# A change to a kernel

A Trainium2 kernel in raw Bass. Each change is traced through the code before it is run; then its result is given, and at the end why.

## The inputs

The reference program's inputs, by name, type and shape:

~~~text
x: float32 [8, 512, 256]
ctx_1024: float32 [8, 64, 256]
condB_tau: float32 [8]
fside_BxS2_0: float32 [8, 64]
condB_pt: float32 [8]
_lenS2: int32 [8]
L0_xcond_Wq: float32 [256, 256]
L0_xcond_bq: float32 [256]
L0_xcond_Wk: float32 [256, 256]
L0_xcond_bk: float32 [256]
L0_xcond_Wv: float32 [256, 256]
L0_xcond_bv: float32 [256]
L0_xcond_Wo: float32 [256, 256]
L0_xcond_bo: float32 [256]
L0_ffn_gate_w: float32 [256, 8]
L0_ffn_w1: float32 [8, 256, 512]
L0_ffn_b1: float32 [8, 512]
L0_ffn_ln1_g: float32 [8, 512]
L0_ffn_ln1_b: float32 [8, 512]
L0_ffn_w2: float32 [8, 512, 256]
L0_ffn_b2: float32 [8, 256]
L0_ffn_ln_g: float32 [256]
L0_ffn_ln_b: float32 [256]
L1_xcond_Wq: float32 [256, 256]
L1_xcond_bq: float32 [256]
L1_xcond_Wk: float32 [256, 256]
L1_xcond_bk: float32 [256]
L1_xcond_Wv: float32 [256, 256]
L1_xcond_bv: float32 [256]
L1_xcond_Wo: float32 [256, 256]
L1_xcond_bo: float32 [256]
L1_ffn_W1: float32 [256, 1024]
L1_ffn_b1: float32 [1024]
L1_ffn_quantum_phases: float32 [1024]
L1_ffn_quantum_weights_real: float32 [1024]
L1_ffn_quantum_weights_imag: float32 [1024]
L1_ffn_W2: float32 [1024, 256]
L1_ffn_b2: float32 [256]
L2_xcond_W_a: float32 [256, 256]
L2_xcond_W_c: float32 [256, 512]
L2_ffn_router_w: float32 [8, 256]
L2_ffn_w1: float32 [8, 1024, 256]
L2_ffn_b1: float32 [8, 1024]
L2_ffn_w2: float32 [8, 256, 1024]
L2_ffn_b2: float32 [8, 256]
L3_xcond_Wq: float32 [256, 256]
L3_xcond_bq: float32 [256]
L3_xcond_Wk: float32 [256, 256]
L3_xcond_bk: float32 [256]
L3_xcond_Wv: float32 [256, 256]
L3_xcond_bv: float32 [256]
L3_xcond_Wo: float32 [256, 256]
L3_xcond_bo: float32 [256]
L3_ffn_w_gate: float32 [1024, 256]
L3_ffn_w_up: float32 [1024, 256]
L3_ffn_w_down: float32 [256, 1024]
~~~

## The kernel

This version passes the check below. Parts that the changes do not touch are left out, as marked.

~~~python
from contextlib import ExitStack
import numpy as np
import concourse.bass as bass
from concourse import mybir
F32 = mybir.dt.float32
BF16 = mybir.dt.bfloat16
I32 = mybir.dt.int32
U32 = mybir.dt.uint32
ALU = mybir.AluOpType
ACT = mybir.ActivationFunctionType
AX = mybir.AxisListType
P = 128
NB, SEQ, D = 8, 512, 256
TPB = SEQ // P
NT = NB * TPB
DC = D // P
S = 64
# ... lines 18 to 22 left out
DSPLIT = 3
VW = DK + 1
E, TOPK = 8, 2
F0, F1, F2, F3 = 512, 1024, 1024, 1024
NTILES = TOPK * NT + E - 1
EPS = 1e-5
MAGIC = 1.5 * 2.0 ** 23
TWO_PI = 2.0 * np.pi
# ... lines 31 to 38 left out
C_PART = C_J + NTILES
C_HI = C_PART + 1
C_I = C_HI + TOPK * NT
C_SPARE = C_I + P
C_N = C_SPARE + NTILES
def constants():
# ... lines 45 to 56 left out
    c[:, C_HI:C_HI + TOPK * NT] = 1 + np.arange(TOPK * NT)
    c[:, C_I:C_I + P] = p
    c[:, C_SPARE:C_SPARE + NTILES] = P * (1 + TOPK * NT + np.arange(NTILES)) + p[:, None]
# ... lines 60 to 78 left out
class Core:
    def __init__(self, nc, ctx, a):
# ... lines 81 to 104 left out
        self.ys = nc.dram_tensor("rows_out", [(1 + TOPK * NT + NTILES) * P, D], F32, kind="Internal").ap()
        self.src, self.dst = (sb(n, [P, NTILES], U32) for n in ("src", "dst"))
        self.wt = [sb(f"wt{j}", [P, NT]) for j in range(TOPK)]
# ... lines 108 to 174 left out
class Norm:
    def __init__(self, k, sem, name, shift=None):
        self.k, self.shift = k, shift
        self.taken, self.chain, self.var, self.done = (sem(name + n) for n in ("_st", "_ch", "_var", "_rstd"))
# ... lines 179 to 191 left out
    def root(self, pool, b):
        k, tiles = self.k, bass.ds(b * TPB, TPB)
        pool.wait_ge(self.var, b + 1)
        pool.tensor_scalar(k.var[:, tiles], k.var[:, tiles], EPS, None, ALU.add).then_inc(self.chain, 1)
        if self.shift is not None:
            pool.tensor_scalar(k.less[:, tiles], k.mean[:, tiles], -1.0, None, ALU.mult).then_inc(self.less, 1)
        pool.wait_ge(self.chain, b + 1)
        pool.tensor_tensor(k.rstd[:, tiles], k.var[:, tiles], k.half[:, tiles], ALU.pow).then_inc(self.done, 1)
        if self.shift is not None:
            pool.wait_ge(self.less, b + 1)
            pool.wait_ge(self.done, b + 1)
            pool.tensor_tensor(self.shift[:, tiles], k.less[:, tiles], k.rstd[:, tiles], ALU.mult).then_inc(self.centred, 1)
class LoopNorm(Norm):
# ... lines 205 to 220 left out
    def root(self, pool, b):
        k, tiles = self.k, bass.ds(b * TPB, TPB)
        pool.wait_ge(self.var, b + 1)
        pool.tensor_tensor(k.rstd[:, tiles], k.lnt[:, 2, tiles], k.half[:, tiles], ALU.pow).then_inc(self.done, 1)
class Arrival:
    def __init__(self, k, sb, sem, nm, shift):
        self.k = k
        self.got = [[sb(f"{nm}g{j}_{r}", [P, TPB, D]) for r in range(2)] for j in range(TOPK)]
        self.y_in = [sem(f"{nm}y_in{r}") for r in range(2)]
        self.scaled, self.part, self.whole = (sem(nm + c) for c in ("scaled", "part", "whole"))
# ... lines 231 to 236 left out
    def fetch(self, sp, b):
        wait_pos(sp, self.whole, (b - 1) * TPB)
        for j in range(TOPK):
            sp.dma_start(self.got[j][b % 2][:, :, :], expert_rows(self.k, j, b)).then_inc(self.y_in[b % 2], 16)
    def add(self, dve, b):
        k = self.k
        for n in range(b * TPB, (b + 1) * TPB):
            self.landed(dve, n)
            for j, added in enumerate((self.part, self.whole)):
# ... lines 246 to 248 left out
    def scale_first(self, act, n):
        k, got = self.k, self.rows(0, n)
        self.landed(act, n)
        act.activation(got, got, ACT.Copy, scale=k.wt[0][:, n:n + 1]).then_inc(self.scaled, 1)
    def add_first(self, pool, n):
        k = self.k
        pool.wait_ge(self.scaled, n - 2 * TPB + 1)
        pool.tensor_tensor(k.xt(n), k.xt(n), self.rows(0, n), ALU.add).then_inc(self.part, 1)
    def add_second(self, dve, n):
        k = self.k
        self.landed(dve, n)
        dve.wait_ge(self.part, n + 1)
# ... lines 261 to 275 left out
def attention(nc, k, L):
# ... lines 277 to 281 left out
    with ctx:
# ... lines 283 to 300 left out
        val_b, sum_b = ps(nm + "val", [P, DC * 2 * P]), ps(nm + "sum", [P, DC * 2 * P])
        out_b, pr_b = ps(nm + "out", [P, 512]), ps(nm + "pr", [P, 512])
        last_b = [out_b, sc_b[0], sc_b[1]]
        rows = lambda c: tr_b[c].rearrange("p s q -> p (s q)")
        k.att_loads += ATT_LOADS
        cx_in = [sem(f"{nm}cx_in{b}") for b in range(NB)]
        va_zero, va_init, bq_done = sem(nm + "va_zero"), sem(nm + "va_init"), sem(nm + "bq_done")
        z_done, xb_done = sem(nm + "z_done"), sem(nm + "xb_done")
        filled, drained, k_done, v_done = (sem(nm + c) for c in ("filled", "drained", "k_done", "v_done"))
        s_ps, s_max, s_sub = (sem(nm + c) for c in ("s_ps", "s_max", "s_sub"))
        t_ps, t_evac, o_ps, o_ln, o_rec, o_norm = (
            sem(nm + c) for c in ("t_ps", "t_evac", "o_ps", "o_ln", "o_rec", "o_norm"))
        y_ps, x_added = sem(nm + "y_ps"), sem(nm + "x_added")
        split, d_in = sem(nm + "split"), sem(nm + "d_in")
        loading, k.loading = k.loading, False
        arrival = Arrival(k, sb, sem, nm + "ar_", shift) if k.arriving == 2 else None
        normed = NormedArrival(k, sb, sem, nm + "ar_", shift) if k.arriving == 0 else None
        k.arriving = None
        coming = arrival or normed
        in_norm = coming.norm if coming else Norm(k, sem, nm + "in", shift) if loading else None
        centred = in_norm.centred if in_norm else sem(nm + "centred")
        router = RouterFront(k, sb, sem, nm + "r_", L, 2) if L == 0 else None
        late_ps, late_copied = sem(nm + "late_ps"), sem(nm + "late_copied")
        out_norm = Norm(k, sem, nm + "out", k.shift if router else None)
        lag = 1 if router else 2
        ternary = k.ternary if L == 3 else None
        if ternary:
            ternary.signals(sem, nm + "f3_")
        if loading:
            rest = sb(nm + "rest", [P, NB * S])
            part = [sb(f"{nm}part{j}", [P, NB * S], BF16) for j in range(DSPLIT)]
        FILLS, KV, ZT, Q = 5, 1, 2, 4
        DRAINS = 4
        with nc.Block() as block:
            @block.sync
            def _(sp):
# ... lines 337 to 350 stand in the diff
                        router.store(sp, r)
                    router.all_stored(sp)
            @block.gpsimd
            def _(pool):
                for s in range(2):
                    pool.memset(va[s][:, :, :, :], 0.0).then_inc(va_zero, 1)
                pool.memset(of[:, :, :], 0.0).then_inc(va_zero, 1)
                pool.wait_ge(va_zero, 3)
                for j in range(2):
                    pool.memset(of[j * S:(j + 1) * S, j, :], 1.0).then_inc(va_init, 1)
                pool.wait_ge(va_init, 2)
                if ternary:
                    ternary.constants(pool)
                def add_bias(b):
# ... lines 365 to 383 stand in the diff
                for b in range(NB):
                    if arrival:
                        if b + 1 < NB:
                            add_bias(b + 1)
                        if b + 3 < NB:
# ... lines 389 to 420 stand in the diff
                    if arrival and b + 3 < NB:
                        for t in range(2, TPB):
                            arrival.add_first(pool, (b + 3) * TPB + t)
                    if not coming and b + 1 < NB:
                        add_bias(b + 1)
                    if router:
                        if b == 0:
                            pool.wait_ge(router.post_in, 16)
                        if b > 2:
                            router.add_post(pool, b - 3)
                if router:
                    for r in range(NB - 3, AHEAD):
                        router.add_post(pool, r)
                for b in range(NB - lag, NB):
                    out_norm.root(pool, b)
            @block.tensor
            def _(pe):
                def turn(b, c):
                    if c == 0:
                        pe.wait_ge(z_done, b + 1)
                        pe.wait_ge(k_done, b + 1)
                        pe.wait_ge(v_done, b + 1)
                    else:
                        pe.wait_ge(drained, DRAINS * b + 1)
                    for i in range(TPB):
                        mm = pe.transpose(pr_b[:, i * P:(i + 1) * P], z[:, i, c * P:(c + 1) * P], k.ident)
                    mm.then_inc(filled, 1)
                def queries(b, c):
                    pe.wait_ge(drained, DRAINS * b + 2 + c)
                    for kk in range(DC):
                        mm = pe.matmul(pr_b[:, :], w["q"][:, kk, c * P:(c + 1) * P], zT[:, kk, :],
                                       start=(kk == 0), stop=(kk == DC - 1))
                    mm.then_inc(filled, 1)
                def keys_values(b):
                    pe.wait_ge(cx_in[b], 16)
# ... lines 456 to 506 left out
                def step(b, s):
                    for t in range(TPB):
# ... lines 509 to 511 left out
                        elif b + 1 < NB:
# ... lines 513 to 521 left out
                        elif t == 3 and router:
# ... lines 523 to 536 left out
                        elif b > 0:
# ... lines 538 to 572 left out
            def _(act):
                def normalise(b):
                    act.wait_ge(centred, b + 1)
                    wait_pos(act, filled, FILLS * (b - 1) + ZT + 1)
                    for t in range(TPB):
                        n = b * TPB + t
                        o = act.activation(z[:, t, :], k.xt(n), ACT.Identity, bias=shift[:, n:n + 1],
                                           scale=k.rstd[:, n:n + 1])
                    o.then_inc(z_done, 1)
                def drain_turn(b, c):
                    act.wait_ge(filled, FILLS * b + ZT + c)
                    act.activation(zT[:, c, :], pr_b[:, :], ACT.Copy).then_inc(drained, 1)
                def delta_rows(b, s):
                    act.activation(dl[s][:, :], k.delta[:, b * S:(b + 1) * S], ACT.Copy)
                def drain_queries(b, s, c):
                    act.wait_ge(filled, FILLS * b + Q + c)
                    act.activation(qT[s][:, c, :], pr_b[:, :], ACT.Identity, bias=bqt[:, c, b:b + 1],
                                   scale=k.tau[:, b:b + 1]).then_inc(drained, 1)
                def reciprocals(pair):
                    act.wait_ge(o_ps, pair + 1)
                    act.activation(rec[:, :], sum_b[:, :], ACT.Ln).then_inc(o_ln, 1)
                    act.wait_ge(o_ln, pair + 1)
                    act.activation(rec[:, :], rec[:, :], ACT.Exp, scale=-1.0).then_inc(o_rec, 1)
                def step(b, s):
                    more = b + 1 < NB
                    for t in range(TPB):
                        n = b * TPB + t
                        if t == 1 and more:
                            drain_turn(b + 1, 1)
                        if t == 2:
                            reciprocals(2 * b)
                            if more:
                                delta_rows(b + 1, 1 - s)
                                drain_queries(b + 1, 1 - s, 1)
                        for g in range(GROUPS):
                            act.wait_ge(t_ps, 2 * n + g + 1)
                            act.activation(pT[t // 2][:, g * SLOTS:(g + 1) * SLOTS, t % 2, :], tr_b[g][:, :, :],
                                           ACT.Exp).then_inc(t_evac, 1)
                        if t == 0:
                            if b > 0:
                                reciprocals(2 * b - 1)
                            if more:
                                drain_turn(b + 1, 0)
                        if t == 1 and more:
                            drain_queries(b + 1, 1 - s, 0)
                        if arrival and b + 3 < NB and t in (1, 2):
                            for i in range(2):
# ... lines 620 to 634 stand in the diff
                        if normed and t == 3 and b + 5 < NB:
                            normed.scale(act, 0, b + 5)
                        if router and n >= 2 * TPB - 1:
                            router.normalise(act, n - 2 * TPB + 1, out_norm.centred)
                        if ternary and b > 4 and t == 1:
                            for i in (0, 1):
                                ternary.round_weights(act, 2 * (b - 5) + i)
                if loading:
                    act.dma_start(rest[:, :], a["delta"].partition_broadcast(P)).then_inc(d_in, 16)
                act.preload_act_table_set("natural_log_exp_and_others")
                if normed:
                    normed.normalise_sum(act, 0)
                normalise(0)
                for c in range(DC):
                    drain_turn(0, c)
                if normed:
                    normed.normalise_sum(act, 1)
                else:
                    normalise(1)
                act.wait_ge(bq_done, 2 if loading else 1)
                if loading:
                    act.wait_ge(split, 7 + DSPLIT - 1)
                delta_rows(0, 0)
# ... lines 658 to 668 stand in the diff
                for b in range(NB):
                    step(b, b % 2)
                reciprocals(2 * NB - 1)
                if ternary:
                    ternary.round_rows(act)
                if router:
                    first = (AHEAD - 1) * TPB
                    for m in range(first + 1, first + TPB):
                        router.normalise(act, m, out_norm.centred)
                    act.wait_ge(late_ps, 1)
                    act.activation(router.zT[(AHEAD - 1) % 2][:, :, P:3 * P].rearrange("p c (t q) -> p t c q", t=2),
                                   rows(0).rearrange("p (t c q) -> p t c q", t=2, c=DC), ACT.Copy).then_inc(late_copied, 1)
                    act.wait_ge(late_ps, 2)
                    act.activation(router.zT[(AHEAD - 1) % 2][:, :, 3 * P:4 * P],
                                   rows(1)[:, 0:D].rearrange("p (c q) -> p c q", c=DC), ACT.Copy).then_inc(late_copied, 1)
            @block.vector
            def _(dve):
                def centre():
                    dve.scalar_tensor_tensor(shift[:, :], k.mean[:, :], -1.0, k.rstd[:, :],
                                             ALU.mult, ALU.mult).then_inc(centred, NB)
                def statistics(b):
                    dve.wait_ge(k.x_in[b], 16)
                    for t in range(TPB):
                        in_norm.statistics(dve, b * TPB + t)
                    in_norm.moments(dve, b)
                def drain_keys(b, s):
                    dve.wait_ge(filled, FILLS * b + KV)
                    for c in range(DC):
                        v = dve.scalar_tensor_tensor(
                            kb[s][:, c * GW:(c + 1) * GW].rearrange("p (h l) -> p h l", h=HPG),
                            pr_b[:, None, c * S:(c + 1) * S].to_broadcast([P, HPG, S]), bk[:, c:c + 1],
                            k.cst[:, C_HM:C_HM + HPG, None].to_broadcast([P, HPG, S]), ALU.add, ALU.mult)
                    v.then_inc(k_done, 1)
                def drain_values(b, s):
                    dve.wait_ge(filled, FILLS * b + KV)
                    wait_pos(dve, o_ps, 2 * (b - 1))
                    for j in range(2):
                        h = slice(j * S, (j + 1) * S)
                        v = dve.tensor_tensor(
                            va[s][h, :, j, :],
                            pr_b[h, P:2 * P].rearrange("p (c e) -> p c e", c=H // 2),
                            bv[h, :].rearrange("p (c j e) -> p c j e", c=H // 2, j=2)[:, :, j, :], ALU.add)
                    v.then_inc(v_done, 1)
# ... lines 712 to 721 left out
                def scale(pair, u):
                    dve.wait_ge(o_rec, pair + 1)
                    dve.tensor_tensor(oT[u][:, :, :, :].rearrange("p c t q -> p (c t q)"), val_b[:, :], rec[:, :],
                                      ALU.mult).then_inc(o_norm, 1)
# ... lines 726 to 740 left out
                def split_delta():
# ... lines 742 to 744 left out
                    dve.wait_ge(d_in, 16)
                    then(1, dve.tensor_scalar(rest[:, :], rest[:, :], DK ** -0.5, None, ALU.mult))
                    then(2, dve.tensor_copy(part[0][:, :], rest[:, :]))
                    then(3, dve.tensor_tensor(rest[:, :], rest[:, :], part[0][:, :], ALU.subtract))
                    then(4, dve.tensor_copy(part[1][:, :], rest[:, :]))
                    then(5, dve.tensor_tensor(rest[:, :], rest[:, :], part[1][:, :], ALU.subtract))
                    then(6, dve.tensor_copy(part[2][:, :], rest[:, :]))
                    then(7, dve.tensor_scalar(k.delta[:, :], part[0][:, :], k.cst[:, C_SPLIT:C_SPLIT + 1], None, ALU.mult))
                    for j in range(1, DSPLIT):
                        then(7 + j, dve.scalar_tensor_tensor(k.delta[:, :], part[j][:, :],
                                                             k.cst[:, C_SPLIT + j:C_SPLIT + j + 1], k.delta[:, :],
                                                             ALU.mult, ALU.add))
                def step(b, s):
                    more = b + 1 < NB
                    for t in range(TPB):
                        n = b * TPB + t
                        if router and t == 0 and b > 3:
                            take_logits(b - 4)
                        if t == 0 and more:
                            drain_values(b + 1, 1 - s)
                        if t < TPB - 1 or more:
                            softmax(n + 1, t + 1)
                        if t == 0 and b > 0:
                            scale(2 * b - 1, 1)
                        if t == 2:
                            scale(2 * b, 0)
                        if t == 3 and b + 2 < NB:
                            drain_keys(b + 2, s)
                        if t == 3:
                            dve.wait_ge(xb_done, b + 1)
                        if t == 3 or b > 0:
                            residual(n - 3)
                        if arrival and b + 2 < NB and t == 0:
                            for i in range(TPB):
                                arrival.add_second(dve, (b + 2) * TPB + i)
# ... lines 780 to 792 stand in the diff
                        if loading and b + 2 < NB and t == 1:
                            statistics(b + 2)
                        if t == 3 - lag and b >= lag:
                            out_norm.moments(dve, b - lag)
                        if ternary and t == 1:
                            for i in (0, 1):
                                if 0 < b < 4:
                                    ternary.sum_half(dve, 2 * (b - 1) + i)
                                if 3 < b < 7:
                                    ternary.clip_weights(dve, 2 * (b - 4) + i)
                        if ternary and n == NT - TPB - 1:
                            ternary.normalise(dve, out_norm.done)
                        if ternary and n == NT - 1:
                            ternary.scales(dve)
                if loading:
                    statistics(0)
                    dve.wait_ge(k.small_in, 32)
                    dve.tensor_scalar(k.tau[:, :], k.tau[:, :], DK ** -0.5, None, ALU.mult).then_inc(bq_done, 1)
                    dve.wait_ge(bq_done, 1)
                dve.wait_ge(k.att_in, 16 * k.att_loads)
                for c in range(DC):
                    v = dve.tensor_scalar(bqt[:, c, :], k.tau[:, :], bq[:, c:c + 1], None, ALU.mult)
                v.then_inc(bq_done, 1)
                dve.wait_ge(va_zero, 2)
                if arrival:
                    arrival.add(dve, 0)
                    arrival.statistics(dve, 0)
                if normed:
                    normed.sum_alone(dve, 0)
# ... lines 822 to 835 stand in the diff
                if loading:
                    statistics(1)
                    split_delta()
                if arrival:
                    arrival.add(dve, 1)
                    arrival.statistics(dve, 1)
                softmax(0, 0)
                drain_keys(1, 1)
                for b in range(NB):
                    step(b, b % 2)
                if router:
                    take_logits(NB - 4)
                else:
                    out_norm.moments(dve, NB - 2)
                scale(2 * NB - 1, 1)
                for t in range(1, TPB):
                    residual(NT - TPB + t, last_b[t - 1])
                    if router and t == 1:
                        take_logits(NB - 3)
                out_norm.moments(dve, NB - 1)
                if router:
                    take_logits(AHEAD - 1)
def dispatch(nc, k, L):
    ctx, sb, ps, sem = scoped(k)
    nm = f"r{L}_"
    NJ = TOPK * NT // CHUNKS
    EARLY = AHEAD * TPB
    with ctx:
        gate = k.gate
        if L == 0:
            post_b, post_in = sb(nm + "post_b", [P, D]), sem(nm + "post_in")
        work = sb(nm + "work", [P, 4 * DC * SEQ])
        taken = [0]
        def late(width, dtype=F32):
            words = -(-width // (2 if dtype == BF16 else 1))
            at, taken[0] = taken[0], taken[0] + words
            assert taken[0] <= 3 * DC * SEQ
            part = work[:, at:at + words]
            return part.bitcast(BF16) if dtype == BF16 else part
# ... lines 875 to 880 left out
        hot, prod = (old[c].rearrange("p (j t e) -> p j t e", j=TOPK, t=NT) for c in "vo")
# ... lines 882 to 884 left out
        slot16, tile16 = (sb(nm + n, [P, TOPK * NT], BF16) for n in ("slot16", "tile16"))
        top = [sb(f"{nm}top{j}", [P, NT]) for j in range(TOPK)]
        gap, den = sb(nm + "gap", [P, NT]), sb(nm + "den", [P, NT])
        rank, turn_of, tile_of = (sb(nm + n, [P, TOPK * NT]) for n in ("rank", "turn", "tile"))
# ... lines 889 to 902 left out
        with nc.Block() as block:
# ... lines 904 to 947 left out
            def _(act):
# ... lines 949 to 952 left out
                for t in range(TPB):
                    n = EARLY + t
                    act.activation(z[:, t * D:(t + 1) * D], k.xt(n), ACT.Identity, bias=k.shift[:, n:n + 1],
                                   scale=k.rstd[:, n:n + 1]).then_inc(z_done, 1)
# ... lines 957 to 961 left out
                for c in range(CHUNKS):
                    s = c % 2
                    act.wait_ge(hot_done, c + 1)
                    for i in range(NJ // 2):
                        act.activation(names[s][:, i, 0, :], at_tile[s][:, i, :], ACT.Copy, scale=1.0 + c * NJ + i)
                    act.activation(names[s][:, :, 1, :], at_tile[s][:, :, :], ACT.Copy,
                                   scale=k.cst[:, C_PART:C_PART + 1]).then_inc(lo_done, 1)
# ... lines 969 to 982 left out
            def _(dve):
# ... lines 984 to 988 left out
                def select(tiles):
                    src = lgt[:, tiles, :]
                    bc = lambda t: t.to_broadcast([P, tiles.stop - tiles.start, E])
                    for j in range(TOPK):
# ... lines 993 to 1032 left out
                then(dve.tensor_tensor(both(prod), both(hot), pp[:, None, 0:NT * E].to_broadcast([P, TOPK, NT * E]), ALU.mult))
# ... lines 1034 to 1049 left out
                then(dve.tensor_tensor(each(prod), each(hot), start[:, None, :].to_broadcast([P, TOPK * NT, E]), ALU.mult))
# ... lines 1051 to 1090 left out
def experts(nc, k, L):
# ... lines 1092 to 1098 left out
    with ctx:
# ... lines 1100 to 1116 left out
        y_b = ps(nm + "py", [P, 512])
# ... lines 1118 to 1125 left out
        with nc.Block() as block:
# ... lines 1127 to 1172 left out
            def _(act):
# ... lines 1174 to 1177 left out
                def step(j, s, first, more):
                    e = act.value_load(k.owner[0:1, bass.ds(j, 1)], min_val=0, max_val=E - 1)
                    act.wait_ge(hT_ps, j + 1)
                    for f in range(FC):
                        col = bass.ds(e * FC + f, 1)
                        g = act.activation(hT[s][:, f, :], hT_b[:, f, :], ACT.Gelu, bias=bt[:, col],
                                           scale=gt[:, col] if norm else 1.0)
# ... lines 1185 to 1229 left out
            def _(pool):
                def root(j):
                    pool.wait_ge(var, j + 1)
                    pool.tensor_tensor(rs[j % 2][:, :], ve[j % 2][:, :], k.half[:, 0:1], ALU.pow).then_inc(rsq, 1)
                for j in range(A + 1):
                    fetch_rows(pool, k, j, xin, xT_ps)
                for j in range(A):
                    root(j)
                fetch_rows(pool, k, A + 1, xin, xT_ps)
                for j in range(NTILES):
# ... lines 1240 to 1243 left out
                    if j + A < NTILES:
                        root(j + A)
# ... lines 1246 to 1375 left out
class RouterFront:
# ... lines 1377 to 1396 left out
    def normalise(self, act, m, centred):
        k, r, t = self.k, m // TPB, m % TPB
        if t == 0:
            act.wait_ge(centred, r + 1)
            if r > 1:
                act.wait_ge(self.copied, TPB * (r - 1))
                act.wait_ge(self.stored[r % 2], 16 * (r // 2))
        act.activation(self.z[r % 2][:, t, :], k.xt(m), ACT.Identity, bias=k.shift[:, m:m + 1],
                       scale=k.rstd[:, m:m + 1]).then_inc(self.z_done, 1)
# ... lines 1406 to 1430 left out
class NormedArrival:
    def __init__(self, k, sb, sem, nm, shift):
        self.k = k
        part = lambda i: k.w2[:, i * (TPB * D):(i + 1) * (TPB * D)].rearrange("p (t d) -> p t d", t=TPB)
        self.u = [part(r) for r in range(R)]
        self.y = [[part(R + R * j + r) for r in range(R)] for j in range(TOPK)]
        self.g = sb(nm + "g", [P, D])
        self.u_shift = sb(nm + "u_shift", [P, NT])
        self.rows_in = [sem(f"{nm}rows_in{r}") for r in range(R)]
        self.g_in, self.scaled, self.part, self.summed, self.u_done, self.u_scaled, self.x_done = (
            sem(nm + c) for c in ("g_in", "scaled", "part", "summed", "u_done", "u_scaled", "x_done"))
        self.u_norm = Norm(k, sem, nm + "u", self.u_shift)
        self.norm = Norm(k, sem, nm + "in", shift)
    def landed(self, eng, b):
        eng.wait_ge(self.rows_in[b % R], 48 * (b // R) + 48)
    def fetch(self, sp, b):
        wait_pos(sp, self.x_done, b - R + 1)
        at = P + b * SEQ
        src = self.k.zs[at:at + SEQ, :].rearrange("(t p) d -> p t d", p=P)
        sp.dma_start(self.u[b % R], src).then_inc(self.rows_in[b % R], 16)
        for j in range(TOPK):
            sp.dma_start(self.y[j][b % R], expert_rows(self.k, j, b)).then_inc(self.rows_in[b % R], 16)
        if b == 0:
            sp.dma_start(self.g[:, :], self.k.a["L0_ffn_ln_g"].partition_broadcast(P)).then_inc(self.g_in, 16)
    def sum_alone(self, dve, b):
        self.landed(dve, b)
        for j in range(TOPK):
            for t in range(TPB):
                n, at = b * TPB + t, self.u[b % R][:, t, :]
                done = self.part if j == 0 else self.summed
                if j:
                    dve.wait_ge(self.part, n + 1)
                dve.scalar_tensor_tensor(at, self.y[j][b % R][:, t, :], self.k.wt[j][:, n:n + 1], at,
                                         ALU.mult, ALU.add).then_inc(done, 1)
    def scale(self, act, j, b):
        self.landed(act, b)
        for t in range(TPB):
# ... lines 1468 to 1478 stand in the diff
    def sum_statistics(self, dve, b):
        for t in range(TPB):
            dve.wait_ge(self.summed, b * TPB + t + 1)
            self.u_norm.statistics(dve, b * TPB + t, self.u[b % R][:, t, :])
        self.u_norm.moments(dve, b)
    def normalise_sum(self, act, b):
        act.wait_ge(self.u_norm.centred, b + 1)
        for t in range(TPB):
            n, at = b * TPB + t, self.u[b % R][:, t, :]
            o = act.activation(at, at, ACT.Identity, bias=self.u_shift[:, n:n + 1], scale=self.k.rstd[:, n:n + 1])
        o.then_inc(self.u_done, 1)
    def gain(self, eng, b):
        u = self.u[b % R]
        eng.wait_ge(self.g_in, 16)
        eng.wait_ge(self.u_done, b + 1)
        eng.tensor_tensor(u, u, self.g[:, None, :].to_broadcast([P, TPB, D]), ALU.mult).then_inc(self.u_scaled, 1)
    def add_sum(self, eng, b):
        xs = self.k.x[:, b * (TPB * D):(b + 1) * (TPB * D)].rearrange("p (t d) -> p t d", t=TPB)
        eng.wait_ge(self.u_scaled, b + 1)
        eng.tensor_tensor(xs, xs, self.u[b % R], ALU.add).then_inc(self.x_done, 1)
    def statistics(self, dve, b):
        dve.wait_ge(self.x_done, b + 1)
        for t in range(TPB):
            self.norm.statistics(dve, b * TPB + t)
        self.norm.moments(dve, b)
def expert_rows(k, j, b):
    at = P + (j * NT + b * TPB) * P
    return k.ys[at:at + SEQ, :].rearrange("(t p) d -> p t d", p=P)
def load_expert_constants(eng, k, L):
    for t, (name, spread) in zip(k.expert_constants, (("b2", True), ("bt", False), ("b1", True), ("gt", False)
                                                      )[:4 if L == 0 else 2]):
        src = k.a[f"L{L}_ffn_{name}"]
        eng.dma_start(t[:, :], src.partition_broadcast(P) if spread else src).then_inc(k.const_in, 16)
        k.consts += 16
def mixture(nc, k, L):
# ... lines 1514 to 1540 left out
def quantum_ffn(nc, k):
# ... lines 1542 to 1546 left out
    with ctx:
# ... lines 1548 to 1562 left out
        with nc.Block() as block:
# ... lines 1564 to 1567 left out
            def _(pool):
# ... lines 1569 to 1574 left out
                with pool.Fori(1, NB) as b:
                    bias(b)
                    norm.root(pool, b - 1)
                norm.root(pool, NB - 1)
            @block.vector
            def _(dve):
# ... lines 1581 to 1614 left out
                def normalise(b, s, t):
                    m = b * TPB + t
                    if t == 0:
                        wait_pos(dve, zT_ps, b - 1)
                    o = dve.tensor_scalar(z[s][:, t, :], k.xt(m), k.mean[:, bass.ds(m, 1)],
                                          k.rstd[:, bass.ds(m, 1)], ALU.subtract, ALU.mult)
                    if t == TPB - 1:
                        o.then_inc(z_done, 1)
# ... lines 1623 to 1652 left out
                def step(b, s, after):
                    dve.wait_ge(b_done, b + 1)
                    def between(f):
                        if f < TPB and after(2):
                            normalise(b + 2, s, f)
                        if f % 2 == 1:
                            residual(b, f // 2)
                        elif f > 0:
# ... lines 1661 to 1668 left out
                for b in range(2):
                    for t in range(TPB):
                        normalise(b, b, t)
# ... lines 1672 to 1674 left out
            def _(act):
                act.wait_ge(v, F1_CHAIN - 5)
                act.activation(cs[:, :, :], half_t[:, :, :], ACT.Sin, scale=TWO_PI).then_inc(sc, 1)
# ... lines 1678 to 1681 left out
                def turns(m, f):
                    act.wait_ge(h_ps, m + 1)
                    act.activation(u[f % HS][:, :], hb[f % HS][:, :], ACT.Identity, bias=c_[:, 1, f:f + 1],
                                   scale=0.1 / TWO_PI).then_inc(u_done, 1)
                def sines(m, f):
                    act.wait_ge(frac, m + 1)
                    act.activation(u[f % HS][:, :], u[f % HS][:, :], ACT.Sin, scale=TWO_PI).then_inc(sine, 1)
# ... lines 1689 to 1748 left out
def window_attention(nc, k):
# ... lines 1750 to 1752 left out
    with ctx:
# ... lines 1754 to 1779 left out
        with nc.Block() as block:
# ... lines 1781 to 1797 left out
            def _(dve):
# ... lines 1799 to 1816 left out
                def normalise(b, s):
                    wait_pos(dve, zT_ps, b - 1)
                    for t in range(TPB):
                        m = b * TPB + t
                        o = dve.tensor_scalar(z[s][:, t, :], k.xt(m), k.mean[:, bass.ds(m, 1)],
                                              k.rstd[:, bass.ds(m, 1)], ALU.subtract, ALU.mult)
                    o.then_inc(z_done, 1)
# ... lines 1824 to 1857 left out
                def step(b, s, after):
# ... lines 1859 to 1861 left out
                    if after(2):
                        normalise(b + 2, s)
                    if not is_first(b):
                        statistics(b - 1)
                normalise(0, 0)
                normalise(1, 1)
# ... lines 1868 to 1873 left out
            def _(pool):
                for b in range(NB):
                    norm.root(pool, b)
            @block.scalar
            def _(act):
                act.wait_ge(v, 9)
                act.activation(gauss[:, :], dist[:, :], ACT.Exp, scale=-1.0 / DEV_POW).then_inc(ga, 1)
# ... lines 1881 to 1892 left out
                def step(b, s, after):
# ... lines 1894 to 1906 left out
                    for t in range(TPB):
# ... lines 1908 to 1910 left out
                        if b == NB - 1:
                            router.normalise(act, (b - 1) * TPB + t, norm.centred)
                    if 0 < b < NB - 1:
                        for t in range(TPB):
                            router.normalise(act, (b - 1) * TPB + t, norm.centred)
# ... lines 1916 to 1920 left out
                for half, of in enumerate((rb, bank[:, 0, :])):
# ... lines 1922 to 1924 left out
            def _(pe):
# ... lines 1926 to 1994 left out
                for half, to in enumerate((rb, last_rb)):
                    turn_rows(AHEAD - 1, half, to)
                router.logits(pe, AHEAD - 1, tb[:, D:LG])
class TernaryHead:
# ... lines 1999 to 2006 left out
    def signals(self, sem, nm):
        self.magic_set, self.summed, self.mean_done, self.scale_done, self.clip, self.clipped, self.rounded = (
# ... lines 2009 to 2014 left out
    def sum_half(self, dve, i):
        j, half = i // 2, i % 2
        dve.wait_ge(self.k.f3_in, 16 * (j + 1))
        dve.tensor_reduce(self.wsum[:, half, j:j + 1], self.k.f3_raw[j][:, half * F3:(half + 1) * F3], AX.X, ALU.add,
                          apply_absolute_value=True).then_inc(self.summed, 1)
    def totals(self, pe, bank):
        pe.wait_ge(self.summed, 6)
# ... lines 2022 to 2037 left out
    def round_weights(self, act, i):
        j, part = i // 2, slice(i % 2 * F3, (i % 2 + 1) * F3)
        act.wait_ge(self.magic_set, 2)
        act.wait_ge(self.clipped, j + 1)
        act.activation(self.wq["gud"[j]][:, part], self.k.f3_raw[j][:, part], ACT.Identity,
                       bias=self.down[:, :]).then_inc(self.rounded, 1)
    def normalise(self, dve, normed):
        k = self.k
        dve.wait_ge(normed, 1)
        for t in range(TPB):
            dve.tensor_scalar(self.z[:, t, :], k.xt(t), k.mean[:, t:t + 1], k.rstd[:, t:t + 1],
                              ALU.subtract, ALU.mult).then_inc(self.z_done, 1)
# ... lines 2050 to 2058 left out
    def round_rows(self, act):
        act.wait_ge(self.z_scale, 1)
        for t in range(TPB):
            act.activation(self.z[:, t, :], self.z[:, t, :], ACT.Identity, bias=self.up[:, :],
                           scale=self.sc[:, t:t + 1]).then_inc(self.z_round, 1)
def ternary_ffn(nc, k, out):
# ... lines 2065 to 2068 left out
    with ctx:
# ... lines 2070 to 2094 left out
        with nc.Block() as block:
            @block.vector
            def _(dve):
                def normalise(b, s, tiles):
                    wait_pos(dve, x_ps, DC * b - DC)
                    for t in tiles:
                        m = b * TPB + t
                        dve.tensor_scalar(z[s][:, t, :], k.xt(m), k.mean[:, bass.ds(m, 1)], k.rstd[:, bass.ds(m, 1)],
                                          ALU.subtract, ALU.mult).then_inc(z_done, 1)
# ... lines 2104 to 2133 left out
                def step(b, s, after):
                    for t in range(TPB):
# ... lines 2136 to 2138 left out
                        elif after(1):
# ... lines 2140 to 2144 left out
                        if t < 2 and after(2):
                            normalise(b + 2, s, (2 * t, 2 * t + 1))
# ... lines 2147 to 2151 left out
                normalise(1, 1, range(TPB))
# ... lines 2153 to 2159 left out
            def _(act):
                def round_z(b, s, tiles):
                    act.wait_ge(z_scale, b + 1)
                    for t in tiles:
                        act.activation(z[s][:, t, :], z[s][:, t, :], ACT.Identity, bias=up[:, :],
                                       scale=sc[:, t:t + 1]).then_inc(z_round, 1)
# ... lines 2166 to 2168 left out
                def silu(m, t, s):
                    act.wait_ge(g_ps, m + 1)
                    act.activation(g_[t % 2][:, :], gb[:, :], ACT.Silu, scale=sg[s][:, t:t + 1]).then_inc(g_done, 1)
                def round_h(m, t):
                    act.wait_ge(h_scale, m + 1)
                    act.activation(h[t % 2][:, :], h[t % 2][:, :], ACT.Identity, bias=up[:, :],
                                   scale=hs[t % 2][:, :]).then_inc(h_round, 1)
# ... lines 2176 to 2178 left out
                def step(b, s, after):
                    for t in range(TPB):
# ... lines 2181 to 2186 left out
                        elif after(1):
# ... lines 2188 to 2286 left out
def build(nc, a, out, stages="a0 m0 a1 f1 w2 m2 a3 f3"):
    nothing = lambda sp: None
    with ExitStack() as ctx:
# ... lines 2290 to 2296 left out
        def run(st, ahead=nothing):
# ... lines 2298 to 2302 left out
            elif st[0] == "m":
# ... lines 2304 to 2306 left out
            elif st == "f1":
                quantum_ffn(nc, k)
            elif st == "w2":
                window_attention(nc, k)
            elif st == "f3":
# ... lines 2312 to 2417 left out
~~~

## The check

Each version is built for the chip and then run in the instruction-level simulator with its race detector on. The run must end, and the outputs must be finite and agree with the reference within bounds. A version can fail by a data race, a semaphore race, a deadlock, NaN or inf, wrong values, a read of memory that it has not written, or a refusal by the build. The simulator fills memory that was never written with NaN and refuses most reads of bytes that still belong to an earlier tile. The race detector takes semaphore waits and drains, with what follows from them, as order. Queue order serves between TensorE's matmuls and transposes, except in the row-tile case below; on another engine it does not order a compute instruction's write after an earlier compute instruction's read, whatever the distance. It also counts as data races, when nothing orders them, two engines on one PSUM bank and 32-partition quadrant, reads included; two matmuls from different row tiles of one tiling mode into one bank and quadrant; and two Pool instructions in which different Q7 cores both read or both write the same 16 partitions, the cores being counted from each operand's start partition. A wait on an engine's compute instruction covers its earlier compute instructions. Most reads of SBUF or PSUM bytes last written under another tensor's name are refused, padding included.

## Change 1, to the kernel above

~~~diff
--- before.py
+++ after.py
@@ -337,14 +337,14 @@
                 for b in range(NB):
                     if loading and b:
                         load_x(sp, k, b)
-                    if coming and b < 2:
+                    if coming and b < (2 if arrival else 3):
                         coming.fetch(sp, b)
                     sp.dma_start(cx[:, b, :, :], a["ctxT"][b]).then_inc(cx_in[b], 16)
                 if router:
                     router.load(sp)
                 k.ahead(sp)
                 if coming:
-                    for b in range(2, NB):
+                    for b in range(2 if arrival else 3, NB):
                         coming.fetch(sp, b)
                 if router:
                     for r in range(AHEAD):
@@ -365,19 +365,21 @@
                     pool.wait_ge(z_done, b + 1)
                     xs = k.x[:, b * (TPB * D):(b + 1) * (TPB * D)].rearrange("p (t d) -> p t d", t=TPB)
                     pool.tensor_tensor(xs, xs, bo[:, None, :].to_broadcast([P, TPB, D]), ALU.add).then_inc(xb_done, 1)
-                for b in range(2):
-                    if normed:
-                        normed.u_norm.root(pool, b)
-                    if in_norm:
+                if normed:
+                    normed.u_norm.root(pool, 0)
+                    in_norm.root(pool, 0)
+                    normed.u_norm.root(pool, 1)
+                    normed.u_norm.root(pool, 2)
+                elif in_norm:
+                    for b in range(2):
                         in_norm.root(pool, b)
-                if normed:
-                    normed.sum(pool, 2)
                 pool.wait_ge(k.att_in, 16 * k.att_loads)
                 add_bias(0)
                 if normed:
-                    normed.u_norm.root(pool, 2)
+                    in_norm.root(pool, 1)
                     normed.gain(pool, 2)
                     normed.add_sum(pool, 2)
+                    normed.sum(pool, 3)
                 if arrival:
                     for t in range(TPB):
                         arrival.add_first(pool, 2 * TPB + t)
@@ -389,32 +391,17 @@
                             for t in range(2):
                                 arrival.add_first(pool, (b + 3) * TPB + t)
                     if normed:
-                        if b == 0:
-                            normed.sum(pool, 3, (0,))
-                            in_norm.root(pool, 2)
-                            normed.sum(pool, 3, (1,))
-                            normed.u_norm.root(pool, 3)
-                            normed.sum(pool, 4, (0,))
-                        elif b == 1:
-                            normed.gain(pool, 3)
-                            normed.sum(pool, 4, (1,))
-                            normed.add_sum(pool, 3)
-                            normed.u_norm.root(pool, 4)
-                            in_norm.root(pool, 3)
-                        elif b == 2:
-                            normed.gain(pool, 4)
-                            normed.add_sum(pool, 4)
-                        if 1 < b < NB - 3:
+                        if b + 3 < NB:
                             normed.u_norm.root(pool, b + 3)
                         if b + 1 < NB:
                             add_bias(b + 1)
-                        if 0 < b < NB - 4:
+                        if b + 4 < NB:
                             normed.sum(pool, b + 4)
-                        if 1 < b < NB - 3:
+                        if b + 3 < NB:
                             normed.gain(pool, b + 3)
-                    if in_norm and b + 2 < NB and (not normed or b > 1):
+                    if in_norm and b + 2 < NB:
                         in_norm.root(pool, b + 2)
-                    if normed and 1 < b < NB - 3:
+                    if normed and b + 3 < NB:
                         normed.add_sum(pool, b + 3)
                     if b >= lag:
                         out_norm.root(pool, b - lag)
@@ -620,15 +607,10 @@
                                 arrival.scale_first(act, (b + 3) * TPB + 2 * t - 2 + i)
                         if normed:
                             if n == 0:
-                                normed.normalise_sum(act, 2)
                                 normed.scale(act, 0, 4)
-                            if n == TPB:
-                                normed.normalise_sum(act, 3)
-                            if n == 2 * TPB - 2:
-                                normed.normalise_sum(act, 4)
-                            if t == 1 and 1 < b < NB - 3:
+                            if t == (1 if b else 2) and b + 3 < NB:
                                 normed.normalise_sum(act, b + 3)
-                            if t == 1 and b < NB - 4:
+                            if t == 1 and b + 4 < NB:
                                 normed.scale(act, 1, b + 4)
                         if t == 3 and b + 2 < NB:
                             normalise(b + 2)
@@ -658,11 +640,10 @@
                 for c in range(DC):
                     drain_queries(0, 0, c)
                 if normed:
-                    for j in range(TOPK):
-                        normed.scale(act, j, 2)
-                    normalise(1)
+                    normed.normalise_sum(act, 2)
                     for j in range(TOPK):
                         normed.scale(act, j, 3)
+                    normalise(1)
                 if arrival:
                     for t in range(TPB):
                         arrival.scale_first(act, 2 * TPB + t)
@@ -780,13 +761,7 @@
                         if arrival and b + 2 < NB and t == 2:
                             arrival.statistics(dve, b + 2)
                         if normed:
-                            if n == 0:
-                                normed.sum_statistics(dve, 2)
-                            if n == TPB - 1:
-                                normed.sum_statistics(dve, 3)
-                            if n == TPB + 1:
-                                normed.sum_statistics(dve, 4)
-                            if t == 0 and 1 < b < NB - 3:
+                            if t == (0 if b else 1) and b + 3 < NB:
                                 normed.sum_statistics(dve, b + 3)
                             if t == 2 and b + 2 < NB:
                                 normed.statistics(dve, b + 2)
@@ -822,14 +797,17 @@
                     normed.sum_statistics(dve, 0)
                 if not in_norm:
                     centre()
-                drain_keys(0, 0)
-                drain_values(0, 0)
                 if normed:
                     normed.sum_alone(dve, 1)
                     normed.gain(dve, 0)
                     normed.add_sum(dve, 0)
                     normed.statistics(dve, 0)
                     normed.sum_statistics(dve, 1)
+                drain_keys(0, 0)
+                drain_values(0, 0)
+                if normed:
+                    normed.sum_alone(dve, 2)
+                    normed.sum_statistics(dve, 2)
                     normed.gain(dve, 1)
                     normed.add_sum(dve, 1)
                     normed.statistics(dve, 1)
@@ -1468,11 +1446,10 @@
             n, at = b * TPB + t, self.y[j][b % R][:, t, :]
             o = act.activation(at, at, ACT.Copy, scale=self.k.wt[j][:, n:n + 1])
         o.then_inc(self.scaled, 1)
-    def sum(self, pool, b, names=range(TOPK)):
+    def sum(self, pool, b):
         u = self.u[b % R]
-        for j in names:
-            done = self.summed if j else self.part
-            pool.wait_ge(self.scaled, 2 * (b - 2) + j + 1)
+        for j, done in enumerate((self.part, self.summed)):
+            pool.wait_ge(self.scaled, 2 * (b - 3) + j + 1)
             if j:
                 pool.wait_ge(self.part, (b + 1) * TPB)
             pool.tensor_tensor(u, u, self.y[j][b % R], ALU.add).then_inc(done, TPB)
~~~

### Trace

1. Hunks, in diff order.
   - SP: for `normed`, `fetch(2)` moves before the ctx loads. This touches `u`, `y` and `rows_in`.
   - Pool prologue: the roots become u0, in0, u1, u2, then after `add_bias(0)` come in1, `gain(2)`, `add_sum(2)`, `sum(3)`. `sum(2)` disappears.
   - Pool loop: uniform over b, namely u-root(b+3), bias(b+1), `sum(b+4)`, `gain(b+3)`, in-root(b+2), `add_sum(b+3)`.
   - ACT step: `scale(0,4)` stays at n=0. `normalise_sum(b+3)` goes to t=2 for b=0 and t=1 otherwise. `scale(1,b+4)` stays at t=1.
   - ACT prologue: `scale(j,2)` is dropped, `normalise_sum(2)` added, and `normalise(1)` follows `scale(j,3)`.
   - DVE step: `sum_statistics(b+3)` goes to t=1 for b=0, else t=0.
   - DVE prologue: `drain_keys(0,0)` and `drain_values(0,0)` move later; `sum_alone(2)` and `sum_statistics(2)` are added.
   - `sum`: the `scaled` threshold becomes `2 * (b - 3) + j + 1`.

2. `scaled` counts. ACT issues scale (0,3),(1,3),(0,4),(1,4), then (0,5) at step 0 t=3, (1,5) at step 1 t=1, (0,6),(1,6),(0,7),(1,7). Each call increments once. `sum(3)` waits 1 and 2, `sum(4)` waits 3 and 4, `sum(7)` waits 9 and 10. The new formula matches every call.

3. `part` and `summed` counts. `sum_alone(0..2)` gives 12 single increments on each. Pool's `sum(3)` adds TPB, so part is 16, exactly its `(b + 1) * TPB`; `sum(4)` reaches 20. Could Pool's increment meet DVE's `wait_ge(self.part, n + 1)` for n up to 11? Before `sum(3)`, Pool runs `in_norm.root(1)`, whose `wait_ge(self.var, 2)` needs DVE's `statistics(1)`. That is issued after `sum_alone(2)` and `sum_statistics(2)`, and a wait on an engine's compute instruction covers its earlier compute instructions. No mixing of increments is left.

4. `u_scaled` and `x_done` have two writers as well: DVE for batches 0 and 1, Pool from 2 on. DVE's `add_sum(1)` waits u_scaled 2 and `statistics(1)` waits x_done 2. Pool's `gain(2)` stands after `in_norm.root(1)`, hence after both. This placement closes it, since `u_norm.root(2)` alone would not wait for `gain(1)`.

5. Prologue liveness.
   - DVE runs `sum_alone(0)`, `sum_statistics(0)`, `sum_alone(1)`, then `gain(0)` on u_done 1. Pool u-root(0) and ACT `normalise_sum(0)` need only batch 0.
   - DVE `statistics(0)` lets Pool in-root(0) finish; ACT `normalise(0)` follows. DVE `sum_statistics(1)` waits only for DVE's own increments.
   - `drain_keys(0,0)` waits filled 1, from PE's first fill. PE `turn(0,0)` waits z_done, k_done and v_done, all now reachable. ACT `drain_turn(0,c)` then runs.
   - ACT `normalise_sum(1)` needs Pool u-root(1), fed by `sum_statistics(1)`. DVE's `sum_alone(2)` and `sum_statistics(2)` precede `gain(1)`, which waits u_done 2. Neither of the added calls depends on ACT.
   - ACT `normalise_sum(2)` needs Pool u-root(2), which precedes `att_in` on Pool and needs u var 3. Pool `add_bias(0)` needs z_done 1, done earlier on ACT.
   - ACT scales batch 3 before `normalise(1)`. It needs `fetch(3)`, which waits at most on an early x_done. The body of `k.ahead` is left out; it stood before the rows ACT required in the prologue in the old order too.
   No cycle appears here.

6. Step 0, with the new middle.
   - Pool: u-root(3) waits u var 4. DVE `sum_statistics(3)` at t=1 waits summed 16, from Pool's `sum(3)` before the loop.
   - Pool bias(1): z_done 2 from ACT `normalise(1)` before the steps. `sum(4)` needs ACT t=0 and t=1 scales.
   - Pool `gain(3)` waits u_done 4: ACT `normalise_sum(3)` at t=2, after the exponentials of t=2. Those need PE and softmax(2), which DVE issues in t=1 ahead of the statistics block.
   - Pool in-root(2): DVE `statistics(2)` at t=2 waits x_done 3, from prologue `add_sum(2)`. ACT `normalise(2)` at t=3 gets centred 3 afterwards.
   The chain ends with `add_sum(3)`, x_done 4.

7. Step 1 and the last trips. DVE t=0 `sum_statistics(4)` uses summed 20 from step 0. ACT t=1 `normalise_sum(4)`, then `scale(1,5)`. Pool's bias(2) takes z_done 3 from ACT step 0 t=3; `gain(4)` takes u_done 5; DVE `statistics(3)` at t=2 takes x_done 4. At b=3, `sum(7)` is the last sum; at b=4, root, gain and add of batch 7; at b=5, in-root(7) after DVE `statistics(7)`. All eight batches are covered once.

8. Do reused `u` and `y` slots race? R's value is left out. `fetch(b)` waits x_done b-R+1, and `add_sum` comes after the sum, statistics, ACT normalisation and gain of that batch by waits. For R=3, `fetch(3)` follows DVE's `add_sum(0)`, which follows its `y` reads; `fetch(5)` follows Pool's `add_sum(2)`, and DVE's reads of batch 2 lie behind the u var 3 wait. If R were 2, the early `fetch(2)` would wait x_done 1, needing no later ctx chunk than batch 0's. Pool never waits `rows_in` itself, but scaled passes on ACT's `landed` wait.

9. Shared `k.var`, `k.mean`, `k.less`, `k.rstd` are per-tile. For batch b the u root, ACT read (u_done), gain, add (x_done), `statistics` and in root form one waited chain. Pool rewriting `k.rstd` tiles 0 in `in_norm.root(0)` comes after ACT's reads through u_done 1. For batch 2 the same chain holds through x_done 3.

10. Moment scratch is in the omitted lines. In the prologue, `sum_alone(2)` waits its own latest part increments before `sum_statistics(2)`, and `statistics(1)` waits x_done 2 from DVE itself, so completion of earlier DVE work is observed between the calls. In steps, softmax calls come between; their lines are left out.

11. Moved drains: `wait_ge(va_zero, 2)` still precedes `drain_values(0,0)`, and PE `turn` still waits k_done and v_done before refilling `pr_b`. No new PSUM pairing arises. The Pool operands that the change moves or adds all cover 128 partitions from 0, so cores keep their own partitions. `sum_alone(2)` uses operand forms already used on DVE for batches 0 and 1, all in SBUF.

12. The riskiest new access is Pool taking over counters at batch 2 and 3, closed by `in_norm.root(1)` standing before `gain(2)`. Next is DVE's `sum_statistics(3)` against Pool's `sum(3)`, closed by the summed wait. No printed line gives a fault; the residual risk is in omitted scratch and `k.ahead` lines. The forecast is a pass.

Verdict before the run: it passes the check (chance of passing: 87 in 100).

### Result

The version passed the check. It also gave the right result on a Trainium2 chip.

## Why change 1 passed

A near version failed with a semaphore race:

~~~text
SemaphoreRace: Pool (I-5308) increments semaphore 242:a1_ar_u_scaled from 2 to 3 and is not ordered after DVE (I-7285)'s wait for it >= 2, which can be met by DVE (I-7283) (incremented it to 2) and also by this update: on hardware the wait may pass after either.
~~~

From that version to this one:

~~~diff
--- before.py
+++ after.py
@@ -377,6 +377,6 @@
                 add_bias(0)
                 if normed:
+                    in_norm.root(pool, 1)
                     normed.gain(pool, 2)
-                    in_norm.root(pool, 1)
                     normed.add_sum(pool, 2)
                     normed.sum(pool, 3)
@@ -632,5 +632,4 @@
                 if normed:
                     normed.normalise_sum(act, 1)
-                    normed.normalise_sum(act, 2)
                 else:
                     normalise(1)
@@ -642,4 +641,5 @@
                     drain_queries(0, 0, c)
                 if normed:
+                    normed.normalise_sum(act, 2)
                     for j in range(TOPK):
                         normed.scale(act, j, 3)
~~~

The easiest place to break is the hand-over of `u_scaled` from DVE to Pool. DVE's `gain` raises it to 1 and 2, and `add_sum(dve, 1)` waits for at least 2. Pool's `gain(pool, 2)` raises it to 3. The rule behind the message: an increment that could also satisfy a wait must be ordered after that wait, or after the increments that the wait counted.

In this version `in_norm.root(pool, 1)` stands before `gain(pool, 2)`. Its `pool.wait_ge(self.var, b + 1)` needs the moments from `normed.statistics(dve, 1)`, which DVE issues after `add_sum(dve, 1)`.

The near version ran `gain(pool, 2)` first. Its `u_done` wait of 3 leads back through `normalise_sum(act, 2)` to `sum_statistics(dve, 2)`, which precedes `gain(dve, 1)`. So nothing ordered Pool's 2 to 3 after the increment by `gain(dve, 1)`, nor after DVE's wait for 2, as the message says of I-5308 and I-7285. There `add_sum(pool, 2)` already stood after the root, which covered `x_done`.

The move of `normalise_sum(act, 2)` behind `drain_queries` gives no such order: those drains need batch 0's keys, values and rows, all earlier on DVE. Moving the root alone was not run.

The trace in hindsight. The forecast was right. Step 4 decided it: it named both writers of `u_scaled`, the placement of `in_norm.root(1)` and why `u_norm.root(2)` would not serve; the near run confirms exactly that. Step 3 gave the same protection for `part`. Step 1 is false in "moves before the ctx loads": `fetch(2)` is issued after ctx chunks 0 and 1 and before chunks 2 to 7; step 8 does not depend on it. The value of R, the moment scratch in steps 8 and 10, and the body of `k.ahead` in step 5 rested on left-out lines. The pass settles those for the checker on this version.

To carry over. When a semaphore's increments pass from one engine to another, check that the new engine's first increment is ordered after the old engine's last increment of that semaphore or after every wait on it that this increment could also satisfy, not merely after an earlier product of that engine.
